# A change to a kernel

A Trainium2 kernel in raw Bass. Each change is traced through the code before it is run; then its result is given, and at the end why.

## The inputs

From the reference program:

~~~python
kernel_name = 'mk_macaron_d1_jaxref_r8_19b785'
_drawn_inputs = setup_inputs
def setup_inputs(seed: int=0):
    np.random.seed(seed)
    _w = jnp.asarray
    def _L0_attn_setup():
        import jax, jax.numpy as jnp
        from jax import lax
        import numpy as np
        D_MODEL, D_INNER, D_STATE, D_CONV, DT_RANK = (128, 256, 16, 4, 64)
        B, L = (2, 128)
        key = jax.random.key(seed)
        ks = jax.random.split(key, 10)
        s = lambda *sh: 1.0 / np.sqrt(sh[0])
        return {'x': jax.random.normal(ks[0], (B, L, D_MODEL), jnp.float32), 'W_in': jax.random.normal(ks[1], (D_MODEL, 2 * D_INNER), jnp.float32) * s(D_MODEL), 'conv_w': jax.random.normal(ks[2], (D_INNER, D_CONV), jnp.float32) * s(D_CONV), 'conv_b': jax.random.normal(ks[3], (D_INNER,), jnp.float32) * 0.1, 'W_x': jax.random.normal(ks[4], (D_INNER, DT_RANK + 2 * D_STATE), jnp.float32) * s(D_INNER), 'W_dt': jax.random.normal(ks[5], (DT_RANK, D_INNER), jnp.float32) * s(DT_RANK), 'b_dt': jax.random.uniform(ks[6], (D_INNER,), jnp.float32, -4.0, -2.0), 'A_log': jnp.log(jnp.broadcast_to(jnp.arange(1, D_STATE + 1, dtype=jnp.float32), (D_INNER, D_STATE))), 'D_param': jnp.ones((D_INNER,), jnp.float32), 'W_out': jax.random.normal(ks[7], (D_INNER, D_MODEL), jnp.float32) * s(D_INNER)}
    _L0_attn_in = _L0_attn_setup()
    def _L0_ffn_setup():
        import jax, jax.numpy as jnp
        import numpy as np
        B, S, H = (2, 128, 128)
        E, F = (8, 512)
        GATE_TEMP = 0.1
        key = jax.random.key(seed)
        ks = jax.random.split(key, 6)
        s_h = 1.0 / np.sqrt(H)
        s_f = 1.0 / np.sqrt(F)
        return {'hidden_states': jax.random.normal(ks[0], (B, S, H), dtype=jnp.float32), 'w_router': jax.random.normal(ks[1], (H, E), dtype=jnp.float32) * s_h, 'w_gating': jax.random.normal(ks[2], (H, E), dtype=jnp.float32) * s_h, 'w_gate': jax.random.normal(ks[3], (E, H, F), dtype=jnp.float32) * s_h, 'w_up': jax.random.normal(ks[4], (E, H, F), dtype=jnp.float32) * s_h, 'w_down': jax.random.normal(ks[5], (E, F, H), dtype=jnp.float32) * s_f}
    _L0_ffn_in = _L0_ffn_setup()
    _d = {'L0_attn_x': _L0_attn_in['x'], 'L0_attn_W_in': _L0_attn_in['W_in'], 'L0_attn_conv_w': _L0_attn_in['conv_w'], 'L0_attn_conv_b': _L0_attn_in['conv_b'], 'L0_attn_W_x': _L0_attn_in['W_x'], 'L0_attn_W_dt': _L0_attn_in['W_dt'], 'L0_attn_b_dt': _L0_attn_in['b_dt'], 'L0_attn_A_log': _L0_attn_in['A_log'], 'L0_attn_D_param': _L0_attn_in['D_param'], 'L0_attn_W_out': _L0_attn_in['W_out'], 'L0_ffn_w_router': _L0_ffn_in['w_router'], 'L0_ffn_w_gating': _L0_ffn_in['w_gating'], 'L0_ffn_w_gate': _L0_ffn_in['w_gate'], 'L0_ffn_w_up': _L0_ffn_in['w_up'], 'L0_ffn_w_down': _L0_ffn_in['w_down']}
    _x0 = _d['L0_attn_x']
    _d['L0_attn_x'] = jax.random.normal(jax.random.fold_in(jax.random.key(seed), 1), (4, 1024, 128), dtype=_x0.dtype)
    del _x0
    return _d
def setup_inputs(seed=0):
    import zlib
    import numpy as np
    out = dict(_drawn_inputs(seed))
    spreads = {'L0_attn_D_param': (1.0, 0.2)}
    factors = {}
    for name, (base, spread) in spreads.items():
        noise = np.random.default_rng([zlib.crc32(name.encode()), seed]).standard_normal(out[name].shape)
        drawn = base * np.exp(spread * noise) if base else spread * noise
        out[name] = jnp.asarray(drawn.astype(out[name].dtype))
    for name, factor in factors.items():
        out[name] = (out[name] * factor).astype(out[name].dtype)
    return out
~~~

## The kernel

This version passes the check below. Parts that the changes do not touch are left out, as marked.

~~~python
from contextlib import ExitStack
import numpy as np
import concourse.bass as bass
from concourse import mybir
ALU = mybir.AluOpType
ACT = mybir.ActivationFunctionType
AX = mybir.AxisListType
F32 = mybir.dt.float32
F32R = mybir.dt.float32r
P = 128
T = 512
NT = 8
SUB = T // P
E = 8
FC = 4
SLOTS = E * FC
NS = 16
RT = 64
LAG = 2
AHEAD = 2
NH = LAG + AHEAD + 1
XR = 5
NA = 3
NG = AHEAD + 1
# ... lines 25 to 31 stand in the diff
NPOS = len(ORDER)
ENDS = (0, NPOS - 1)
POSITION = {kt: p for p, kt in enumerate(ORDER)}
# ... lines 35 to 41 left out
CALM = 1.0
LATEST = 0.3
SIGNAL = {"pe": .14, "v": .12, "a": .15, "p": .1}
# ... lines 45 to 50 stand in the diff
TURN_SUMMED = 1.0
LANDED = 5.5
SETTLED = 2.0
# ... lines 54 to 74 left out
def timetable():
# ... lines 76 to 79 left out
    def step(*what, after=0.0, **work):
        steps.append(what)
        for e, c in work.items():
            clock[e] = max(clock[e], after) + c
            after = clock[e] + SIGNAL[e]
        return after
# ... lines 86 to 107 left out
    def norm(b, what):
# ... lines 109 to 112 left out
        norms[0] += 1
        if what[0] == "x":
            yield from until(loaded_x.get(what[1], 0.0))
# ... lines 116 to 124 stand in the diff
            at = step("ln_quick_x", q, b, after=at, v=.7, a=.9)
        else:
            at = step("ln_sum", q, b, xn["by"], what, after=clock["pe"], a=1.6)
# ... lines 128 to 135 left out
        at = step("ln_t", q, bk, pe=.6)
        xn.update(by=("m_tr", q + 1), lock=False)
# ... lines 138 to 140 left out
        q, b, at = yield from norm(t % XR, ("x", t) if kind == 0 else ("x2", t))
        at = step("p_xh", p, q, b, after=at, a=.52)
        yield from until_v(at + LATEST)
        at = step("p_xl", p, b, after=at, v=.61)
# ... lines 145 to 149 left out
        at = step("p_logits", p, bk, pe=.55, a=1.2)
# ... lines 151 to 153 left out
        at = step("p_max", p, bk[0], after=at, v=.65, p=.5)
# ... lines 155 to 158 left out
        at = step("p_exp", p, after=at, a=3.0)
        at = step("p_norm", p, after=at, p=2.4)
        yield from until_v(at)
        at = step("p_cw", p, after=at, v=.35)
# ... lines 163 to 187 left out
        at = step("cw_t", p, bk, after=at, pe=.15, a=.3)
# ... lines 189 to 196 left out
        at = step("t_tr", p, bk, after=at, pe=.5)
# ... lines 198 to 206 left out
        at = turned_at[p] if p * E + E - 1 in TURNED else weigh(p * E + E - 1)
# ... lines 208 to 215 left out
        q, b, at = yield from norm(t % XR, ("x1", t))
        haste.clear()
        at = step("b_xn", t, q, b, after=at, a=.52)
        yield from until_v(at + LATEST)
        at = step("b_xl", t, q, b, after=at, v=.75)
# ... lines 221 to 245 left out
        at = step("b_x", t, bk, xn["by"], pe=1.75, a=.9)
        step("bc_store", t)
        xn.update(by=("c_bcd", 16 * (t + 1)), lock=False, at=at + 2.0)
        stored.add(t)
        yield from until_v(at + LATEST)
        at = step("b_dtl", t, bk[0], after=at, v=.61)
# ... lines 252 to 259 left out
        at = step("b_soft", t, after=at, a=4.5)
# ... lines 261 to 265 left out
        at = step("b_dx", t, after=at, v=1.2 if t else 2.4)
# ... lines 267 to 330 left out
        at = step("s_yz", t, v=1.17 if t < NT - 1 else 3.5)
# ... lines 332 to 334 left out
        at = step("s_out", t, bk, after=at, pe=1.78)
        put.add(t)
        yield from until_v(at)
        at = step("s_add", t, bk[0], after=at, v=.61)
# ... lines 339 to 399 left out
                side(k)
                clock["pe"] += .3
# ... lines 402 to 416 stand in the diff
    hi_at, split_at = {}, {}
    def high(i):
# ... lines 419 to 428 left out
    def split(i):
        if clock["a"] < clock["pe"] + EASY:
            scalar_splits.add(i)
            at = step("wd_hi", i, a=.31)
        else:
            at = step("wd_hi", i, v=.2)
# ... lines 435 to 443 stand in the diff
        clock["v"] = max(clock["v"], at, sil_at[i]) + .61
        h_at[i] = clock["v"] + SIGNAL["v"]
# ... lines 446 to 448 left out
            low(i - 1)
        side()
# ... lines 451 to 456 stand in the diff
                weigh(nd // FC - 1)
            m = nd + SPLIT
            if m % PAIR == 0 and m in TURNED_SLOTS:
                split_at[m] = split(m)
# ... lines 461 to 466 left out
            if nd % SLOTS == 0:
# ... lines 468 to 511 left out
        self.engine, self.passed = engine, {}
    def wait_ge(self, sem, value):
        if self.passed.get(id(sem), 0) < value:
            self.passed[id(sem)] = value
            self.engine.wait_ge(sem, value)
def macaron_program(nc, x, W_in, conv_w, conv_b, W_x, W_dt, b_dt, A_log, D_param, W_out,
                    w_router, w_gating, w_gate, w_up, w_down, const, out):
    xf = x.rearrange("b (t j p) d -> (b t) p j d", t=2, j=SUB)
    of = out.rearrange("b (t j p) d -> (b t) p j d", t=2, j=SUB)
    steps, scalar_weighs, scalar_rounds, scalar_splits = timetable()
    with ExitStack() as ctx:
        def sb(name, shape, dt=F32):
            return ctx.enter_context(nc.sbuf_tensor(name, shape, dt))
        WG = sb("WG", [P, 2, E, T], F32R)
        WU = sb("WU", [P, 2, E, T], F32R)
        WD = sb("WD", [P, E, FC, P])
# ... lines 528 to 532 left out
        CON = sb("CON", [P, P])
# ... lines 534 to 538 left out
        XT = sb("XT", [P, XR, SUB, P])
        XN = sb("XN", [P, SUB, P])
# ... lines 541 to 543 left out
        XH = sb("XH", [P, 2, 2, T], F32R)
        YE = sb("YE", [P, 2, SUB, P])
        at_hb = nc.sbuf_base
        HB = sb("HB", [P, NH, T])
        HL = nc.alloc_sbuf_tensor_at("HL", [P, NH, T], F32R, offset=at_hb)
# ... lines 549 to 552 left out
        nm = sb("nm", [P, SUB])
        sums = sb("sums", [P, SUB])
        squares = sb("squares", [P, SUB])
        mean = sb("mean", [P, SUB])
        stats = sb("stats", [P, SUB, 6])
        mv = sb("mv", [P, SUB, 2])
# ... lines 559 to 564 stand in the diff
        z2 = sb("z2", [P, SUB, 3, 2])
        zz = sb("zz", [P, SUB, 3])
        CW = sb("CW", [P, 2, SUB, E])
# ... lines 568 to 571 left out
        BC = XN[:, :, :].rearrange("p j d -> p (j d)")
# ... lines 573 to 581 left out
        PS = ctx.enter_context(nc.psum_tensor("PS", [P, 8, T], F32))
        ident = CON[:, 0:P]
        S = {}
        for n in ("c_small c_con c_wr c_acc c_y0 c_y1 c_bcd c_dt o_x init w_hi w_lo dv "
# ... lines 586 to 592 stand in the diff
        for t in range(NT):
            S[f"c_x{t}"] = ctx.enter_context(nc.semaphore(f"c_x{t}"))
        for e in range(E):
# ... lines 596 to 598 left out
        def f32(ap):
            return ap.bitcast(F32)
        def bank(b):
            return PS[:, NG + 4 + b, :]
        stI = DA[:, 0, 0, 0:T]
        stT = DA[:, 0, 1, 192:448]
        def stage(e, k):
            return (HS[:, 0, k, 0:T], HS[:, 1, k, 0:T], HS[:, 2, k, 0:T], DX[:, 1, k, 0:T])[e % 4]
        def gate(i):
            return PS[:, i % NG, :]
        def up(i):
            return PS[:, NG + i % 2, :]
# ... lines 611 to 619 stand in the diff
        def buffer(g):
            return YE[:, BUFFERED.index(g) % 2, :, :]
        def flat(ap):
            return ap.rearrange("p j d -> p (j d)")
# ... lines 624 to 641 left out
        def wait_high_free(eng, i):
            n = TURNED_SLOTS[i]
            if n >= HI_RING:
                eng.wait_ge(S["m_dn"], [k for k in TURNED_SLOTS if TURNED_SLOTS[k] == n - HI_RING][0] + 1)
        def wait_weights_free(eng, i):
            n = TURNED_SLOTS[i]
            if n >= 2 * PAIR:
                eng.wait_ge(S["m_dn"], [k for k in TURNED_SLOTS if TURNED_SLOTS[k] == n - PAIR - 1][0] + 1)
# ... lines 650 to 681 left out
        def wait_x(eng, what):
# ... lines 683 to 691 left out
        def _(sy):
            wt = Waits(sy)
            def w_load(e):
                if e >= 4:
                    wt.wait_ge(S["w_lo"], 2 * (e - 4) + 1)
                sy.dma_start(stage(e, 0), w_gate[e]).then_inc(S[f"c_wg{e}"], 16)
                if e >= 4:
# ... lines 699 to 705 stand in the diff
            sy.dma_start(WR[:, 0:E], w_router).then_inc(S["c_wr"], 16)
            sy.dma_start(WR[:, E:2 * E], w_gating).then_inc(S["c_wr"], 16)
            sy.dma_start(WD[:, 0, :, :], w_down[0].rearrange("(c p) n -> p c n", p=P)).then_inc(S["c_wd0"], 16)
            for e in range(4):
                if e:
                    w_load(e)
                sy.dma_start(XT[:, e + 1, :, :], xf[e + 1]).then_inc(S[f"c_x{e + 1}"], 16)
            nout = 0
            for s in steps:
                if s[0] == "w_load":
                    w_load(s[1])
                elif s[0] == "small_load":
                    for dst, src in ((stI, W_in), (WX[:, :, :], W_x.rearrange("(k p) n -> p k n", p=P)),
# ... lines 719 to 722 left out
                        sy.dma_start(dst, src).then_inc(S["c_small"], 16)
                    for dst, v in ((cb_t, conv_b), (bdt_t, b_dt), (d_t, D_param)):
                        for k in range(2):
                            sy.dma_start(dst[:, k:k + 1], v.rearrange("(k p o) -> k p o", p=P, o=1)[k]).then_inc(S["c_small"], 16)
                elif s[0] == "bc_store":
# ... lines 728 to 731 left out
                    sy.dma_start(BCD[t % 2].rearrange("k n l -> (k n) l"), BC[RT:96, :]).then_inc(S["c_bcd"], 16)
                elif s[0] == "bc_load":
                    m = s[1]
                    t, n = divmod(m, NS)
                    wt.wait_ge(S["c_bcd"], 16 * (t + 1))
# ... lines 737 to 740 left out
                elif s[0] == "cw_store":
                    k = turned_back(s[1]) - 1
                    wt.wait_ge(S["a_ct"], k + 1)
                    sy.dma_start(CWD[k], LR[0:SUB * E, :]).then_inc(S["c_ct"], 16)
                elif s[0] == "cw_load":
# ... lines 746 to 750 left out
                    sy.dma_start(buffer(g), rows.broadcast_to([P, SUB, P])).then_inc(S[rows_loads(g)[0]], 16)
                elif s[0] == "x_load":
                    t = s[1]
                    if t >= XR:
                        wt.wait_ge(S["o_x"], 16 * (t - XR + 1))
                    sy.dma_start(XT[:, t % XR, :, :], xf[t]).then_inc(S[f"c_x{t}"], 16)
                elif s[0] == "out":
                    t = s[1]
                    if nout:
                        wt.wait_ge(S["o_x"], 16 * nout)
                    if POSITION[1, t] < NPOS - 1:
                        wait_position(wt, POSITION[1, t])
# ... lines 763 to 771 stand in the diff
        def _(pe):
            wt = Waits(pe)
            quick = {}
            def three(o, w, m, low, sem):
                pe.matmul(o, w[0], m[0], start=True, stop=False)
                pe.matmul(o, w[1], m[0], start=False, stop=False)
                wt.wait_ge(S[low[0]], low[1])
                pe.matmul(o, w[0], m[1], start=False, stop=True).then_inc(S[sem], 1)
            def idle_product():
                pe.matmul(PS[:, NG + 3, :], HB[:, 0, 0:P], HB[:, 0, :], start=True, stop=True)
            wt.wait_ge(S["init"], 1)
            for _ in range(WARM):
                idle_product()
# ... lines 785 to 804 stand in the diff
                    wt.wait_ge(S["v_xl"], p + 1)
                    wt.wait_ge(S["v_wr"], 1)
# ... lines 807 to 812 stand in the diff
                    e, c = divmod(r, FC)
                    wt.wait_ge(S["w_lo"], 2 * e + 1)
                    wt.wait_ge(S["a_xh"], p + 1)
                    if i >= NG:
                        wt.wait_ge(S["a_sil"], i - NG + 1)
                    cols = slice(c * P, (c + 1) * P)
                    three(gate(i), (WG[:, 0, e, cols], WG[:, 1, e, cols]), (XH[:, p % 2, 0, :], XH[:, p % 2, 1, :]),
                          ("v_xl", p + 1), "m_g")
                elif k == "first":
                    i = s[1]
                    p, r = divmod(i, SLOTS)
                    e, c = divmod(r, FC)
                    wt.wait_ge(S["w_lo"], 2 * e + 2)
                    wt.wait_ge(S["a_xh"], p + 1)
# ... lines 827 to 831 left out
                elif k == "down":
# ... lines 833 to 840 left out
                    if g in TURNED:
# ... lines 842 to 846 left out
                        pe.matmul(turned(g), W[:, 0, c % PAIR, :], high, start=c == 0, stop=False)
                        wt.wait_ge(S["v_wd"], pair(i) + 1)
                        pe.matmul(turned(g), W[:, 1, c % PAIR, :], high, start=False, stop=False)
# ... lines 850 to 865 stand in the diff
                    wt.wait_ge(S["v_cw"], p + 1)
                    pe.transpose(bank(b)[0:SUB * E, 0:P], CW[:, p % 2, :, :].rearrange("p j e -> p (j e)"), ident).then_inc(S["m_ct"], 1)
# ... lines 868 to 892 left out
                elif k == "b_dt":
# ... lines 894 to 898 left out
                    pe.matmul(bank(b), WT[:, 1, j * P:(j + 1) * P], DTI, start=False, stop=True).then_inc(S["m_wt"], 1)
                elif k == "s_out":
# ... lines 901 to 903 left out
                    for j in range(SUB):
                        for c in range(2):
                            z = pe.matmul(bank(b)[:, j * P:(j + 1) * P], Y[:, t % 2, c, j * P:(j + 1) * P], WO[:, c, :],
                                          start=c == 0, stop=c == 1)
                    z.then_inc(S["m_wo"], 1)
        @block.vector
        def _(v):
# ... lines 911 to 916 stand in the diff
            dv = 0
            def own(z):
                nonlocal dv
                z.then_inc(S["dv"], 1)
# ... lines 921 to 931 stand in the diff
                    wt.wait_ge(S["dv"], dv)
                    for j in range(SUB):
                        z = v.bn_aggr(mv[:, j, :], stats[:, j, :])
                    own(z)
                    wt.wait_ge(S["dv"], dv)
# ... lines 937 to 951 stand in the diff
                elif k == "p_max":
                    _, p, b = s
                    wt.wait_ge(S["a_lr"], p + 1)
                    if p:
                        wt.wait_ge(S["p_sub"], p)
                    v.transpose(LT[:, :, :].rearrange("p j r -> p (j r)"), LR[:, :]).then_inc(S["v_lt"], 1)
                    wt.wait_ge(S["v_lt"], p + 1)
                    own(v.tensor_tensor(LT[:, :, 0:16], LT[:, :, 0:16], LT[:, :, 16:32], ALU.add))
                    wt.wait_ge(S["dv"], dv)
                    v.tensor_reduce(mx[:, :, :], LT[:, :, 0:16].rearrange("p j (g e) -> p j g e", g=2), AX.X, ALU.max
                                    ).then_inc(S["v_mx"], 1)
                elif k == "p_cw":
                    p = s[1]
                    wt.wait_ge(S["p_sm"], p + 1)
                    own(v.reciprocal(sm[:, :], sm[:, :]))
                    wt.wait_ge(S["dv"], dv)
                    v.scalar_tensor_tensor(out=CW[:, p % 2, :, :], in0=lg[:, :, 2, :], scalar=0.5,
                                               in1=sm[:, :].unsqueeze(2).broadcast_to([P, SUB, E]), op0=ALU.mult, op1=ALU.mult).then_inc(S["v_cw"], 1)
                elif k == "acc" and s[1] in TURNED:
                    g = s[1]
                    sem, loads = rows_loads(g)
                    wt.wait_ge(S["m_dn"], FC * (g + 1))
# ... lines 974 to 977 left out
                    v.tensor_tensor(to, turned(g), flat(buffer(g)), ALU.mult).then_inc(S["v_ye"], 1)
# ... lines 979 to 983 left out
                elif k == "t_add":
# ... lines 985 to 988 left out
                    v.tensor_tensor(X, X, bank(b), ALU.add).then_inc(S["v_at"], 1)
                elif k == "h_hi" and s[1] not in scalar_rounds:
# ... lines 991 to 993 left out
                    v.tensor_copy(HI[:, TURNED_SLOTS[i] % HI_RING, :], HB[:, i % NH, :]).then_inc(S["v_hh"], 1)
# ... lines 995 to 999 left out
                elif k == "wd_hi" and s[1] not in scalar_splits:
# ... lines 1001 to 1003 left out
                    wt.wait_ge(S[f"c_wd{i // FC % E}"], 16)
                    v.tensor_copy(WDS[:, pair(i) % 2, 0], WD[:, i // FC % E, c:c + PAIR, :]).then_inc(S["v_wh"], 1)
                elif k == "wd_lo":
# ... lines 1007 to 1009 left out
                    v.tensor_tensor(WDS[:, pair(i) % 2, 1], WD[:, i // FC % E, c:c + PAIR, :], f32(WDS[:, pair(i) % 2, 0]),
                                    ALU.subtract).then_inc(S["v_wd"], 1)
                elif k == "acc" and s[1] not in scalar_weighs:
                    g = s[1]
                    p, e = divmod(g, E)
                    last = g == LAST_EXPERT
                    if not last:
                        wt.wait_ge(S["m_dn"], FC * (g + 1))
                    wt.wait_ge(S["v_cw"], p + 1)
                    if e == E - 1 and p in ENDS:
                        wt.wait_ge(S["c_acc"], 16 * added(g))
                        if p in TURNS:
# ... lines 1022 to 1028 stand in the diff
                            if last:
                                z.then_inc(S["v_end"], 1)
                        if not last:
                            z.then_inc(S["v_ye"], 1)
                    else:
                        wait_buffer(wt, g)
                        v.tensor_tensor(buffer(g), expert(g), CW[:, p % 2, :, e].unsqueeze(2).broadcast_to([P, SUB, P]),
                                        ALU.mult).then_inc(S["v_ye"], 1)
                elif k == "first":
                    i = s[1]
                    H = HB[:, i % NH, :]
                    wt.wait_ge(S["a_sil"], i + 1)
                    wt.wait_ge(S["m_u"], i + 1)
                    v.tensor_tensor(H, up(i), H, ALU.mult).then_inc(S["v_h"], 1)
                elif k == "w_split":
                    e = s[1]
                    for kk in s[2]:
                        W = (WG, WU)[kk]
                        wt.wait_ge(S["w_hi"], 2 * e + kk + 1)
                        wt.wait_ge(S[f"c_w{'gu'[kk]}{e}"], 16)
                        v.tensor_tensor(W[:, 1, e, :], stage(e, kk), f32(W[:, 0, e, :]), ALU.subtract).then_inc(S["w_lo"], 1)
                elif k == "r_split":
                    wt.wait_ge(S["c_wr"], 32)
                    own(v.tensor_copy(WRH[:, 0, 0:16], WR[:, :]))
                    wt.wait_ge(S["dv"], dv)
                    v.tensor_tensor(WRH[:, 0, 16:32], WR[:, :], f32(WRH[:, 0, 0:16]), ALU.subtract)
                    v.tensor_copy(WRH[:, 1, 0:16], f32(WRH[:, 0, 0:16]))
                    v.tensor_tensor(WRH[:, 1, 16:32], f32(WRH[:, 0, 0:16]), f32(WRH[:, 0, 0:16]), ALU.subtract).then_inc(S["v_wr"], 1)
                elif k == "set":
                    kk = s[1]
                    wt.wait_ge(S["c_small"], 16 * NSMALL)
                    if kk < 2:
                        hi, lo, src = ((WI[:, 0, :], WI[:, 1, :], stI), (WT[:, 0, :], WT[:, 1, :], stT))[kk]
                        own(v.tensor_copy(hi, src))
                        wt.wait_ge(S["dv"], dv)
                        v.tensor_tensor(lo, src, f32(hi), ALU.subtract)
                    else:
                        wt.wait_ge(S["a_neg"], 1)
                        v.tensor_scalar(aneg[:, :, :], aneg[:, :, :], -1.0, None, ALU.mult).then_inc(S["v_mset"], 1)
                elif k == "b_xl":
# ... lines 1069 to 1071 left out
                    wt.wait_ge(S["m_tr"], q + 1)
                    v.tensor_tensor(RM[:, 1, :], bank(b), f32(RM[:, 0, :]), ALU.subtract).then_inc(S["v_rm"], 1)
# ... lines 1074 to 1085 left out
                elif k == "b_conv":
# ... lines 1087 to 1091 left out
                        wt.wait_ge(S["v_cv"], 6 * t + 2 * (q - 1) + j + 1)
                    v.scalar_tensor_tensor(out=y, in0=xs[:, q:q + T], scalar=cw_t[:, j, q:q + 1], in1=y, op0=ALU.mult,
                                           op1=ALU.add).then_inc(S["v_cv"], 1)
# ... lines 1095 to 1100 stand in the diff
                elif k == "b_dx":
                    t = s[1]
                    dt, dx = XS[:, t % 2, :, 3:3 + T], DX[:, t % 2, :, 0:T]
# ... lines 1104 to 1111 left out
                    v.tensor_tensor(dx, dt, Y[:, t % 2, :, :], ALU.mult).then_inc(S["v_dx"], 1)
                elif k == "b_dtl":
                    _, t, b = s
                    wt.wait_ge(S["a_dbl"], 2 * t + 2)
                    v.tensor_tensor(DTI[RT:2 * RT, :], bank(b)[0:RT, :], f32(DTI[0:RT, :]), ALU.subtract).then_inc(S["v_bc"], 1)
                elif k == "s_b":
# ... lines 1118 to 1128 left out
                    v.tensor_tensor(HS[:, m % HR, :, 0:w], rows.unsqueeze(1).broadcast_to([P, 2, w]), DX[:, t % 2, :, 0:w],
                                    ALU.mult).then_inc(S["v_db"], 1)
                elif k == "s_scan":
# ... lines 1132 to 1139 left out
                    v.tensor_tensor_scan(H, DA[:, m % NA, j, 0:w], H, car[:, j, n:n + 1] if t % 2 else 0.0,
                                         ALU.mult, ALU.add).then_inc(S["v_sc"], 1)
                elif k == "s_hc":
# ... lines 1143 to 1147 left out
                    v.tensor_tensor(H, BCB[:, m % BR, 1, :].unsqueeze(1).broadcast_to([P, 2, T]), H, ALU.mult).then_inc(S["v_hc"], 1)
                elif k == "s_yz":
                    t = s[1]
                    y = Y[:, t % 2, :, :]
                    for j in range(2):
                        wt.wait_ge(S[f"c_y{j}"], 16 * min(NS * (t + 1), NT * NS - LAST))
# ... lines 1154 to 1161 left out
                    v.tensor_tensor(y, y, SZ[:, t % 2, :, :], ALU.mult).then_inc(S["v_yz"], 1)
                elif k == "s_add":
# ... lines 1164 to 1166 left out
                    v.tensor_tensor(X, X, bank(b), ALU.add).then_inc(S["v_x2"], 1)
        @block.scalar
        def _(a):
            wt = Waits(a)
            quick = 0
            for s in steps:
                k = s[0]
                if k == "w_split":
                    e = s[1]
                    for kk in s[2]:
# ... lines 1177 to 1186 stand in the diff
                elif k == "ln_sum":
                    _, q, b, at, what = s
                    wait_x(wt, what)
                    wait_count(wt, at)
                    for j in range(SUB):
                        z = a.activation(XN[:, j, :], XT[:, b, j, :], ACT.Copy, accum_out=sums[:, j:j + 1])
                    z.then_inc(S["a_sum"], 1)
                elif k == "ln_square":
                    _, q, b = s
                    wt.wait_ge(S["a_sum"], q)
                    a.activation(mean[:, :], sums[:, :], ACT.Copy, scale=-1.0 / P).then_inc(S["a_mean"], 1)
# ... lines 1198 to 1201 left out
                elif k == "ln_x":
                    _, q, b = s
                    wt.wait_ge(S["p_nm"], q)
                    for j in range(SUB):
                        z = a.activation(XN[:, j, :], XT[:, b, j, :], ACT.Identity, bias=nm[:, j:j + 1], scale=rs[:, j:j + 1])
                    z.then_inc(S["a_xn"], 1)
                elif k == "p_xh":
                    _, p, q, b = s
                    wt.wait_ge(S["m_tr"], q + 1)
                    if p >= 2:
                        wt.wait_ge(S["m_u"], (p - 1) * SLOTS)
                        wt.wait_ge(S["m_lg"], p - 1)
                    a.activation(XH[:, p % 2, 0, :], bank(b), ACT.Copy).then_inc(S["a_xh"], 1)
# ... lines 1215 to 1304 left out
                elif k == "b_soft":
# ... lines 1306 to 1311 left out
                    a.activation(dx, dx, ACT.Ln, bias=1.0).then_inc(S["a_soft"], 1)
# ... lines 1313 to 1332 left out
                elif k == "s_car":
# ... lines 1334 to 1336 left out
                    a.activation(car[:, :, n], HS[:, m % HR, :, T], ACT.Copy).then_inc(S["a_car"], 1)
        @block.gpsimd
        def _(gp):
            wt = Waits(gp)
            quick = 0
            pl = 0
            def own(z):
                nonlocal pl
                z.then_inc(S["pl"], 1)
                pl += 1
            def after_own():
                wt.wait_ge(S["pl"], pl)
            for s in steps:
                k = s[0]
                if k == "ln_quick":
# ... lines 1352 to 1361 stand in the diff
                    wt.wait_ge(S["v_mx"], p + 1)
                    if p:
                        wt.wait_ge(S["v_cw"], p)
                    gp.tensor_tensor(lg[:, :, 0:2, :], l4, mx[:, :, :].unsqueeze(3).broadcast_to([P, SUB, 2, E]),
                                     ALU.subtract).then_inc(S["p_sub"], 1)
                elif k == "p_norm":
                    p = s[1]
                    wt.wait_ge(S["a_exp"], p + 1)
                    own(gp.tensor_tensor(lg[:, :, 2, :], lg[:, :, 0, :], lg[:, :, 1, :], ALU.mult))
                    after_own()
                    own(gp.tensor_tensor(z4[:, :, :, :], lg[:, :, :, 0:4], lg[:, :, :, 4:8], ALU.add))
                    after_own()
                    own(gp.tensor_tensor(z2[:, :, :, :], z4[:, :, :, 0:2], z4[:, :, :, 2:4], ALU.add))
                    after_own()
                    own(gp.tensor_tensor(zz[:, :, :], z2[:, :, :, 0], z2[:, :, :, 1], ALU.add))
                    after_own()
                    own(gp.tensor_tensor(sm[:, :], zz[:, :, 0], zz[:, :, 1], ALU.mult))
                    after_own()
                    own(gp.tensor_scalar(sm[:, :], sm[:, :], EPS_CW, 0.0, ALU.mult, ALU.add))
                    after_own()
                    gp.tensor_tensor(sm[:, :], sm[:, :], zz[:, :, 2], ALU.add).then_inc(S["p_sm"], 1)
# ... lines 1383 to 1393 stand in the diff
                    p, e = divmod(g, E)
                    if g not in BY_TRANSFER:
                        continue
# ... lines 1397 to 1402 left out
                    to = AT[:, :].rearrange("p (j d) -> p j d", j=SUB) if g in TURNED else XT[:, ORDER[p][1] % XR, :, :]
                    gp.dma_start(to, buffer(g), accum_op=ALU.add).then_inc(S["c_acc"], 16)
                elif k == "b_add":
# ... lines 1406 to 1408 left out
                    gp.dma_start(XS[:, t % 2, :, 3:3 + T], DX[:, t % 2, :, 0:T], accum_op=ALU.add).then_inc(S["c_dt"], 16)
                elif k == "s_hc":
# ... lines 1411 to 1417 left out
                    for j in range(2):
                        if m:
                            wt.wait_ge(S[f"c_y{j}"], 16 * m)
                        gp.dma_start(Y[:, t % 2, j, :], HS[:, m % HR, j, 0:T], accum_op=ALU.add).then_inc(S[f"c_y{j}"], 16)
# ... lines 1422 to 1425 left out
    return np.eye(P, dtype=np.float32)
# ... lines 1427 to 1442 left out
~~~

## The check

Each version is built for the chip and then run in the instruction-level simulator with its race detector on. The run must end, and the outputs must be finite and agree with the reference within bounds. A version can fail by a data race, a semaphore race, a deadlock, NaN or inf, wrong values, a read of memory that it has not written, or a refusal by the build. The simulator fills memory that was never written with NaN and refuses most reads of bytes that still belong to an earlier tile. The race detector takes semaphore waits and drains, with what follows from them, as order. Queue order serves between TensorE's matmuls and transposes, except in the row-tile case below; on another engine it does not order a compute instruction's write after an earlier compute instruction's read, whatever the distance. It also counts as data races, when nothing orders them, two engines on one PSUM bank and 32-partition quadrant, reads included; two matmuls from different row tiles of one tiling mode into one bank and quadrant; and two Pool instructions in which different Q7 cores both read or both write the same 16 partitions, the cores being counted from each operand's start partition. A wait on an engine's compute instruction covers its earlier compute instructions. Most reads of SBUF or PSUM bytes last written under another tensor's name are refused, padding included.

## Change 1, to the kernel above

~~~diff
--- before.py
+++ after.py
@@ -25,7 +25,7 @@
 NB = 4 - NG
 HR = 4
 BR = 3
-WARM = 5
+WARM = 4
 EPS_LN = 1e-5
 EPS_CW = 1e-9
 ORDER = [(0, 0), (0, 1), (0, 2), (0, 3), (1, 0), (0, 4), (1, 1), (0, 5), (1, 2), (0, 6), (0, 7), (1, 3), (1, 4), (1, 5), (1, 6), (1, 7)]
@@ -45,6 +45,7 @@
 BURST = 2
 HURRY = 0
 QUICK = [("x2", NT - 1)]
+FIRST_BY_VECTOR = (1, 2, 3)
 SPARE = 1.0
 SUMMED_LATE = 8
 SUMMED_LAST = 4.5
@@ -116,9 +117,9 @@
         yield from rows_of_x()
         yield from calm()
         if q == 0:
-            at = step("ln_quick", q, b, None, what, after=4.0, v=1.5, p=1.2)
+            at = step("ln_first", b, after=3.5, v=1.2, a=.2)
+            at = step("ln_first_x", b, after=at, v=1.0, a=.5)
             yield "first"
-            at = step("ln_quick_x", q, b, after=at, v=.7, a=.9)
         elif what in QUICK:
             at = step("ln_quick", q, b, xn["by"], what, after=clock["pe"], v=1.5, p=1.2)
             yield from until_v(at)
@@ -402,15 +403,18 @@
     opening = prep(0)
     while next(opening) != "first":
         clock["pe"] += .2
-    step("w_split", 0, (0,), a=.6, v=.7)
-    step("r_split", v=.6)
+    step("w_high", 0, a=.6)
     while next(opening) != "inputs":
         clock["pe"] += .2
+    step("w_low", 0, v=.7)
+    step("r_split", v=.6)
     step("w_split", 0, (1,), a=.6, v=.7)
     sil_at, h_at = {}, {}
+    def gate_of(i):
+        at = step("first_g", i, after=sil_at.get(i - NG, 0.0), pe=.69)
+        sil_at[i] = step("silu", i, after=at, a=.52)
     for i in range(AHEAD):
-        at = step("first_g", i, pe=.69)
-        sil_at[i] = step("silu", i, after=at, a=.52)
+        gate_of(i)
     streams["prep"] = opening
     total = NPOS * SLOTS
     nd = 0
@@ -435,9 +439,8 @@
         return at
     for i in range(total):
         p, r = divmod(i, SLOTS)
-        if i + AHEAD < total:
-            at = step("first_g", i + AHEAD, after=sil_at.get(i + AHEAD - NG, 0.0), pe=.69)
-            sil_at[i + AHEAD] = step("silu", i + AHEAD, after=at, a=.52)
+        if i + AHEAD < total and i + AHEAD != FC:
+            gate_of(i + AHEAD)
             side()
         fill(sil_at[i])
         at = step("first", i, after=h_at.get(i - 2, 0.0), pe=.69)
@@ -451,6 +454,8 @@
         if i >= LAG:
             step("down", i - LAG, after=h_at[i - LAG], pe=.7 if i - LAG in TURNED_SLOTS else .9)
             nd += 1
+            if i + AHEAD == FC:
+                gate_of(i + AHEAD)
             if nd // FC - 1 in WEIGHED_LATER and nd % FC == WEIGHED_LATER[nd // FC - 1]:
                 if nd % SLOTS // FC == 1:
                     finish("prep")
@@ -559,6 +564,7 @@
         rs = sb("rs", [P, SUB])
         ve = sb("ve", [P, SUB])
         mhalf = sb("mhalf", [P, SUB])
+        eps = sb("eps", [P, 1])
         lg = sb("lg", [P, SUB, 3, E])
         mx = sb("mx", [P, SUB, 2])
         z4 = sb("z4", [P, SUB, 3, 4])
@@ -586,7 +592,7 @@
                   "m_ct m_at a_ct a_hh v_hh a_wd v_wh v_hl v_wd v_ts v_at c_ct c_cw0 c_cw1 m_g m_u m_dn m_tr m_lg m_win m_wx m_wt m_wo m_end v_end "
                   "a_ye a_sil a_sum a_mean a_sq a_xn a_car a_lr a_xh a_exp a_neg a_rmh a_win a_tap a_yc a_dbl a_abs a_relu a_sexp a_soft a_yd a_da "
                   "v_h v_mx v_norm v_cw v_ye v_mset v_rm v_halo v_cv v_bc v_db v_sc v_hc v_yz v_x2 v_dt v_dx v_y v_wr v_lt v_xl v_ve v_nm v_xn "
-                  "p_ve p_rs p_nm p_sub p_sm pl").split():
+                  "c_x0b v_mv a_sd v_x0 v_xh p_ve s_rs p_nm p_sub p_sm pl").split():
             S[n] = ctx.enter_context(nc.semaphore(n))
         for b in range(BR):
             S[f"c_bc{b}"] = ctx.enter_context(nc.semaphore(f"c_bc{b}"))
@@ -611,9 +617,10 @@
         def expert(g):
             return PS[:, NG + 2 + g % 2, :].rearrange("p (j d) -> p j d", j=SUB)
         LAST_EXPERT = NPOS * E - 1
+        CUT = SUB - 1
         def part(g, j):
-            if g == LAST_EXPERT and j >= SUB // 2:
-                return PS[:, (NPOS * SLOTS - 3) % NG, (j - SUB // 2) * P:(j - SUB // 2 + 1) * P]
+            if g == LAST_EXPERT and j >= CUT:
+                return PS[:, (NPOS * SLOTS - 3) % NG, (j - CUT) * P:(j - CUT + 1) * P]
             return expert(g)[:, j, :]
         def turned(g):
             return PS[:, NG + 2 + g % 2, :]
@@ -699,7 +706,8 @@
                     wt.wait_ge(S["w_lo"], 2 * (e - 4) + 2)
                 sy.dma_start(stage(e, 1), w_up[e]).then_inc(S[f"c_wu{e}"], 16)
                 sy.dma_start(WD[:, e, :, :], w_down[e].rearrange("(c p) n -> p c n", p=P)).then_inc(S[f"c_wd{e}"], 16)
-            sy.dma_start(XT[:, 0, :, :], xf[0]).then_inc(S["c_x0"], 16)
+            sy.dma_start(XT[:, 0, 0:2, :], xf[0][:, 0:2, :]).then_inc(S["c_x0"], 16)
+            sy.dma_start(XT[:, 0, 2:4, :], xf[0][:, 2:4, :]).then_inc(S["c_x0b"], 16)
             sy.dma_start(stage(0, 0), w_gate[0]).then_inc(S["c_wg0"], 16)
             sy.dma_start(CON[:, :], const).then_inc(S["c_con"], 16)
             sy.dma_start(stage(0, 1), w_up[0]).then_inc(S["c_wu0"], 16)
@@ -763,9 +771,9 @@
                         sy.dma_start(of[t], XT[:, t % XR, :, :]).then_inc(S["o_x"], 16)
                         nout += 1
                     else:
-                        for h in range(2):
-                            wt.wait_ge(S["v_end"], 2 * h + 2)
-                            sy.dma_start(of[t][:, 2 * h:2 * h + 2, :], XT[:, t % XR, 2 * h:2 * h + 2, :]).then_inc(S["o_x"], 16)
+                        for j0, j1 in ((0, CUT), (CUT, SUB)):
+                            wt.wait_ge(S["v_end"], j1)
+                            sy.dma_start(of[t][:, j0:j1, :], XT[:, t % XR, j0:j1, :]).then_inc(S["o_x"], 16)
                             nout += 1
             wt.wait_ge(S["o_x"], 16 * nout)
         @block.tensor
@@ -785,20 +793,27 @@
             for s in steps:
                 if s[0] == "ln_quick_x":
                     quick[s[1]] = len(quick) + 1
+            opened = 0
             for s in steps:
                 k = s[0]
                 if k == "ln_t":
                     _, q, (b, at) = s
                     wait_count(wt, at)
+                    wt.wait_ge(S["c_con"], 16)
+                    if q == 0:
+                        for j in FIRST_BY_VECTOR:
+                            wt.wait_ge(S["v_x0"], j)
+                            pe.transpose(bank(b)[:, j * P:(j + 1) * P], XN[:, j, :], ident)
+                        wt.wait_ge(S["a_xn"], 1)
+                        pe.transpose(bank(b)[:, 0:P], XN[:, 0, :], ident).then_inc(S["m_tr"], 1)
+                        idle_product()
+                        continue
                     wt.wait_ge(S["a_xn"], q + 1)
-                    wt.wait_ge(S["c_con"], 16)
                     for j in range(SUB):
                         if j == 2 and q in quick:
                             wt.wait_ge(S["v_xn"], quick[q])
                         z = pe.transpose(bank(b)[:, j * P:(j + 1) * P], XN[:, j, :], ident)
                     z.then_inc(S["m_tr"], 1)
-                    if q == 0:
-                        idle_product()
                 elif k == "p_logits":
                     _, p, (b, at) = s
                     wait_count(wt, at)
@@ -807,6 +822,21 @@
                     for h in range(2):
                         z = pe.matmul(bank(b)[0:32, :], WRH[:, h, :], XH[:, p % 2, h, :], start=h == 0, stop=h == 1)
                     z.then_inc(S["m_lg"], 1)
+                elif k == "first_g" and s[1] < NG:
+                    opened += 1
+                    if opened < NG:
+                        continue
+                    wt.wait_ge(S["w_hi"], 1)
+                    wt.wait_ge(S["a_xh"], 1)
+                    wt.wait_ge(S["v_xh"], 1)
+                    for i in range(NG):
+                        pe.matmul(gate(i), WG[:, 0, 0, i * P:(i + 1) * P], XH[:, 0, 0, :], start=True, stop=False)
+                    wt.wait_ge(S["v_xl"], 1)
+                    for i in range(NG):
+                        pe.matmul(gate(i), WG[:, 0, 0, i * P:(i + 1) * P], XH[:, 0, 1, :], start=False, stop=False)
+                    wt.wait_ge(S["w_lo"], 1)
+                    for i in range(NG):
+                        pe.matmul(gate(i), WG[:, 1, 0, i * P:(i + 1) * P], XH[:, 0, 0, :], start=False, stop=True).then_inc(S["m_g"], 1)
                 elif k == "first_g":
                     i = s[1]
                     p, r = divmod(i, SLOTS)
@@ -850,16 +880,23 @@
                         wt.wait_ge(S["v_hl"], TURNED_SLOTS[i] + 1)
                         pe.matmul(turned(g), W[:, 0, c % PAIR, :], HL[:, i % NH, :], start=False, stop=c == FC - 1).then_inc(S["m_dn"], 1)
                         continue
-                    if g == LAST_EXPERT:
-                        wt.wait_ge(S["a_sil"], NPOS * SLOTS - 2)
-                    firsts, lasts = ((0, SUB // 2), (SUB // 2 - 1, SUB - 1)) if g == LAST_EXPERT else ((0,), (SUB - 1,))
-                    for j in range(SUB):
+                    if g < LAST_EXPERT:
+                        for j in range(SUB):
+                            z = pe.matmul(part(g, j), HB[:, i % NH, j * P:(j + 1) * P], WD[:, e, c, :],
+                                          start=c == 0 and j == 0, stop=c == FC - 1 and j == SUB - 1)
+                        z.then_inc(S["m_dn"], 1)
+                        continue
+                    wt.wait_ge(S["a_sil"], NPOS * SLOTS - 2)
+                    for j in range(CUT):
                         z = pe.matmul(part(g, j), HB[:, i % NH, j * P:(j + 1) * P], WD[:, e, c, :],
-                                      start=c == 0 and j in firsts, stop=c == FC - 1 and j in lasts)
-                        if g == LAST_EXPERT and c == FC - 1 and j in lasts:
-                            z.then_inc(S["m_end"], 1)
-                    if g < LAST_EXPERT or c < FC - 1:
-                        z.then_inc(S["m_dn"], 1)
+                                      start=c == 0 and j == 0, stop=c == FC - 1 and j == CUT - 1)
+                    if c == FC - 1:
+                        z.then_inc(S["m_end"], 1)
+                        for k in range(FC):
+                            for j in range(CUT, SUB):
+                                z = pe.matmul(part(g, j), HB[:, (i - c + k) % NH, j * P:(j + 1) * P], WD[:, e, k, :],
+                                              start=k == 0 and j == CUT, stop=k == FC - 1 and j == SUB - 1)
+                        z.then_inc(S["m_end"], 1)
                 elif k == "cw_t":
                     _, p, (b, at) = s
                     wait_count(wt, at)
@@ -911,6 +948,7 @@
             wt = Waits(v)
             quick = 0
             v.memset(HB[:, 0, :], 0.0).then_inc(S["init"], 1)
+            v.memset(eps[:, :], EPS_LN).then_inc(S["init"], 1)
             v.memset(mhalf[:, :], -0.5).then_inc(S["init"], 1)
             v.memset(DA[:, :, :, T], 1.0).then_inc(S["init"], 1)
             v.memset(DX[:, :, :, T], 0.0).then_inc(S["init"], 1)
@@ -921,11 +959,45 @@
                 dv += 1
             for s in steps:
                 k = s[0]
-                if k == "ln_quick":
+                if k == "ln_first":
+                    b = s[1]
+                    wt.wait_ge(S["c_x0"], 16)
+                    for j in range(SUB):
+                        if j == 2:
+                            wt.wait_ge(S["c_x0b"], 16)
+                        z = v.bn_stats(stats[:, j, :], XT[:, b, j, :])
+                        if j % 2:
+                            own(z)
+                        if j == 2:
+                            wt.wait_ge(S["dv"], 1)
+                            for k in range(2):
+                                v.bn_aggr(mv[:, k, :], stats[:, k, :])
+                    wt.wait_ge(S["dv"], dv)
+                    for j in range(2, SUB):
+                        z = v.bn_aggr(mv[:, j, :], stats[:, j, :])
+                    z.then_inc(S["v_mv"], 1)
+                elif k == "ln_first_x":
+                    b = s[1]
+                    wt.wait_ge(S["a_sd"], 1)
+                    v.reciprocal(rs[:, :], ve[:, :]).then_inc(S["s_rs"], 1)
+                    wt.wait_ge(S["s_rs"], 1)
+                    wt.wait_ge(S["v_mv"], 1)
+                    v.scalar_tensor_tensor(out=nm[:, :], in0=mv[:, :, 0], scalar=-1.0, in1=rs[:, :], op0=ALU.mult,
+                                           op1=ALU.mult).then_inc(S["v_nm"], 1)
+                    for j in FIRST_BY_VECTOR:
+                        v.tensor_scalar(XN[:, j, :], XT[:, b, j, :], mv[:, j, 0:1], rs[:, j:j + 1], ALU.subtract, ALU.mult
+                                        ).then_inc(S["v_x0"], 1)
+                elif k == "w_low":
+                    wt.wait_ge(S["w_hi"], 1)
+                    v.tensor_tensor(WG[:, 1, 0, :], stage(0, 0), f32(WG[:, 0, 0, :]), ALU.subtract).then_inc(S["w_lo"], 1)
+                elif k == "p_xh" and s[1] == 0:
+                    b = s[3]
+                    wt.wait_ge(S["m_tr"], 1)
+                    v.tensor_copy(XH[:, 0, 0, T // 2:T], bank(b)[:, T // 2:T]).then_inc(S["v_xh"], 1)
+                elif k == "ln_quick":
                     _, q, b, at, what = s
                     wait_x(wt, what)
-                    if q:
-                        wt.wait_ge(S["p_rs"], q)
+                    wt.wait_ge(S["s_rs"], q)
                     for j in range(SUB):
                         z = v.bn_stats(stats[:, j, :], XT[:, b, j, :])
                     own(z)
@@ -937,15 +1009,14 @@
                     v.tensor_scalar(ve[:, :], mv[:, :, 1], EPS_LN, None, ALU.add).then_inc(S["v_ve"], 1)
                 elif k == "ln_quick_x":
                     _, q, b = s
-                    wt.wait_ge(S["p_rs"], q + 1)
-                    if q:
-                        wt.wait_ge(S["a_xn"], q)
-                        wt.wait_ge(S["m_tr"], q)
-                        wt.wait_ge(S["c_bcd"], 16 * NT)
+                    wt.wait_ge(S["s_rs"], q + 1)
+                    wt.wait_ge(S["a_xn"], q)
+                    wt.wait_ge(S["m_tr"], q)
+                    wt.wait_ge(S["c_bcd"], 16 * NT)
                     quick += 1
                     v.scalar_tensor_tensor(out=nm[:, :], in0=mv[:, :, 0], scalar=-1.0, in1=rs[:, :], op0=ALU.mult,
                                            op1=ALU.mult).then_inc(S["v_nm"], 1)
-                    wt.wait_ge(S["v_nm"], quick)
+                    wt.wait_ge(S["v_nm"], quick + 1)
                     for j in range(2, SUB):
                         z = v.tensor_scalar(XN[:, j, :], XT[:, b, j, :], rs[:, j:j + 1], nm[:, j:j + 1], ALU.mult, ALU.add)
                     z.then_inc(S["v_xn"], 1)
@@ -1022,7 +1093,7 @@
                             wt.wait_ge(S["v_at"], turned_back(p))
                         for j in range(SUB):
                             if last:
-                                wt.wait_ge(S["m_end"], j // 2 + 1)
+                                wt.wait_ge(S["m_end"], 1 + (j >= CUT))
                             X = XT[:, ORDER[p][1] % XR, j, :]
                             z = v.scalar_tensor_tensor(out=X, in0=part(g, j), scalar=CW[:, p % 2, j, e:e + 1], in1=X,
                                                        op0=ALU.mult, op1=ALU.add)
@@ -1095,6 +1166,8 @@
                 elif k == "p_xl":
                     _, p, b = s
                     wt.wait_ge(S["a_xh"], p + 1)
+                    if p == 0:
+                        wt.wait_ge(S["v_xh"], 1)
                     if p >= 2:
                         wt.wait_ge(S["m_u"], (p - 1) * SLOTS)
                     v.tensor_tensor(XH[:, p % 2, 1, :], bank(b), f32(XH[:, p % 2, 0, :]), ALU.subtract).then_inc(S["v_xl"], 1)
@@ -1177,10 +1250,25 @@
                         W = (WG, WU)[kk]
                         wt.wait_ge(S[f"c_w{'gu'[kk]}{e}"], 16)
                         a.activation(W[:, 0, e, :], stage(e, kk), ACT.Copy).then_inc(S["w_hi"], 1)
+                elif k == "w_high":
+                    wt.wait_ge(S["c_wg0"], 16)
+                    a.activation(WG[:, 0, 0, :], stage(0, 0), ACT.Copy).then_inc(S["w_hi"], 1)
+                elif k == "ln_first":
+                    wt.wait_ge(S["init"], 2)
+                    wt.wait_ge(S["v_mv"], 1)
+                    a.activation(ve[:, :], mv[:, :, 1], ACT.Sqrt, bias=eps[:, :]).then_inc(S["a_sd"], 1)
+                elif k == "ln_first_x":
+                    b = s[1]
+                    wt.wait_ge(S["v_nm"], 1)
+                    a.activation(XN[:, 0, :], XT[:, b, 0, :], ACT.Identity, bias=nm[:, 0:1], scale=rs[:, 0:1]).then_inc(S["a_xn"], 1)
+                elif k == "p_xh" and s[1] == 0:
+                    b = s[3]
+                    wt.wait_ge(S["m_tr"], 1)
+                    a.activation(XH[:, 0, 0, 0:T // 2], bank(b)[:, 0:T // 2], ACT.Copy).then_inc(S["a_xh"], 1)
                 elif k == "ln_quick_x":
                     _, q, b = s
                     quick += 1
-                    wt.wait_ge(S["v_nm"], quick)
+                    wt.wait_ge(S["v_nm"], quick + 1)
                     for j in range(2):
                         z = a.activation(XN[:, j, :], XT[:, b, j, :], ACT.Identity, bias=nm[:, j:j + 1], scale=rs[:, j:j + 1])
                     z.then_inc(S["a_xn"], 1)
@@ -1352,10 +1440,9 @@
                     q = s[1]
                     quick += 1
                     wt.wait_ge(S["v_ve"], quick)
-                    wt.wait_ge(S["init"], 4)
-                    if q:
-                        wt.wait_ge(S["a_xn"], q)
-                    gp.tensor_tensor(rs[:, :], ve[:, :], mhalf[:, :], ALU.pow).then_inc(S["p_rs"], 1)
+                    wt.wait_ge(S["init"], 5)
+                    wt.wait_ge(S["a_xn"], q)
+                    gp.tensor_tensor(rs[:, :], ve[:, :], mhalf[:, :], ALU.pow).then_inc(S["s_rs"], 1)
                 elif k == "p_max":
                     _, p, b = s
                     l4 = LT[:, :, 0:16].rearrange("p j (g e) -> p j g e", g=2)
@@ -1383,11 +1470,11 @@
                 elif k == "ln_square":
                     _, q, b = s
                     wt.wait_ge(S["a_sq"], q)
-                    wt.wait_ge(S["init"], 4)
+                    wt.wait_ge(S["init"], 5)
                     gp.tensor_scalar(ve[:, :], squares[:, :], 1.0 / P, EPS_LN, ALU.mult, ALU.add).then_inc(S["p_ve"], 1)
                     wt.wait_ge(S["p_ve"], q)
-                    gp.tensor_tensor(rs[:, :], ve[:, :], mhalf[:, :], ALU.pow).then_inc(S["p_rs"], 1)
-                    wt.wait_ge(S["p_rs"], q + 1)
+                    gp.tensor_tensor(rs[:, :], ve[:, :], mhalf[:, :], ALU.pow).then_inc(S["s_rs"], 1)
+                    wt.wait_ge(S["s_rs"], q + 1)
                     gp.tensor_tensor(nm[:, :], mean[:, :], rs[:, :], ALU.mult).then_inc(S["p_nm"], 1)
                 elif k == "acc":
                     g = s[1]
~~~

### Trace

1. Hunks in order.
- `WARM` 5→4; new `FIRST_BY_VECTOR = (1, 2, 3)`.
- Timetable: q == 0 uses `ln_first`, `ln_first_x`; `w_split(0,(0,))` becomes `w_high` and `w_low`; `r_split` moves later; `gate_of(FC)` is deferred behind a `down`.
- New SBUF `eps` [P,1]; new semaphores `c_x0b v_mv a_sd v_x0 v_xh`; `p_rs` renamed `s_rs`.
- `part`: cut of the last expert moves to `CUT = 3`.
- Sync: the x0 load is split in two (`c_x0`, `c_x0b`); the last store is split at CUT.
- PE: `ln_t` for q == 0; batched `first_g` for i < NG into `gate(0..2)`; last expert `down` reordered, its `m_dn` increments dropped.
- Vector: `eps` memset; `ln_first`, `ln_first_x`, `w_low`, `p_xh` for p = 0 (reads `bank(b)[:, 256:512]`); `v_nm` counts +1; `m_end` wait; `p_xl` waits `v_xh`.
- Scalar: `w_high`, `ln_first` (Sqrt), `ln_first_x`, `p_xh` for p = 0 (reads `bank(b)[:, 0:256]`).
- GpSimd: `init` 4→5, `s_rs`.

2. Constants. AHEAD = 2, NG = 3, NB = 1, NH = 5, FC = 4, SLOTS = 32, NPOS = 16, total = 512, LAST_EXPERT = 127. `PS` is [128, 8, 512] fp32, so each middle index is one 2 KiB bank. `bank(b) = PS[:, NG + 4 + b, :]` is bank 7 for b = 0. `gate(i)` uses banks 0–2, `up` 3–4, `expert` 5–6.

3. `init` counts. The vector memsets increment in order: HB (1), eps (2), mhalf (3), DA (4), DX (5). Scalar `ln_first` waits `init` 2 before reading `eps` as bias, which is the eps memset. GpSimd waits 5, covering `mhalf`. PE waits 1 for HB. Other `init` waits, if any, lie in the lines left out. The printed ones agree with the new count.

4. Vector `ln_first`. j = 0, 1: `bn_stats` after `c_x0` 16, which covers `XT[:, 0, 0:2]`; `own` at j = 1 makes dv = 1. j = 2: waits `c_x0b` 16, `bn_stats`, then waits `dv` 1 and aggregates `stats[:, 0]`, `stats[:, 1]`. This is the first `own` on the engine, since `r_split` comes after `ln_first`, so value 1 is the j = 1 instruction. The inner `for k in range(2)` rebinds `k`, but the branch is already chosen and `k = s[0]` resets it next trip. Each read of `stats` follows a wait.

5. Sqrt and reciprocal. Scalar waits `v_mv` 1, which covers all four `bn_aggr`, and writes `ve = Sqrt(var + eps)`, `a_sd` 1. `eps[:, :]` is a [128,1] fp32 SBUF pointer bias, a legal form. Vector waits `a_sd` 1, writes `rs = 1/ve`, `s_rs` 1, waits on it, and writes `nm = -mean·rs`, `v_nm` 1. `XN[:, 1..3] = (x − mean)·rs`, `v_x0` 1, 2, 3; both pointer scalars are fp32. Scalar writes `XN[:, 0]` after `v_nm` 1, `a_xn` 1. Its read of `XT[:, 0, 0]` follows `c_x0` through the chain v_nm ← vector's wait. `s_rs` stands at 1 after q = 0, as `p_rs` did, and `v_nm` gets one extra, matched by `quick + 1` on both engines: the single remaining quick norm waits for 2.

6. PE `ln_t`, q = 0. j = 1 waits `v_x0` 1, j = 2 waits 2, j = 3 waits 3; these are the counts of step 5. Then `a_xn` 1 and the transpose of slice 0, which carries `m_tr` 1. The Trainium skill, "TensorE: Matmul & The Clock Gate", states that matmuls complete in program order, so this increment covers all four writes into bank 7.

7. `p_xh` for p = 0. The step is `("p_xh", p, q, b)`, so `s[3]` is the same b on both engines. The lines:
- Scalar: `wt.wait_ge(S["m_tr"], 1)`, then `a.activation(XH[:, 0, 0, 0:T // 2], bank(b)[:, 0:T // 2], ACT.Copy).then_inc(S["a_xh"], 1)`.
- Vector: `wt.wait_ge(S["m_tr"], 1)`, then `v.tensor_copy(XH[:, 0, 0, T // 2:T], bank(b)[:, T // 2:T]).then_inc(S["v_xh"], 1)`.
Both new branches stand before the general `p_xh` branch or replace its absence, so both are emitted. Columns 0–255 are bytes 0–1023 and columns 256–511 bytes 1024–2047 of bank 7, each on all 128 partitions, so all four quadrants are shared.

8. Does any wait order the two reads? The vector's earlier waits: `init` none, `c_x0`, `c_x0b`, `dv`, `a_sd` 1, `s_rs`, `v_mv`, `m_tr` 1. Through `m_tr` it knows scalar's `a_xn` 1. `a_xh` is first waited on in `p_xl`, after the copy. The scalar's earlier waits: `init` 2, `v_mv`, `v_nm` 1, `c_wg0`, `m_tr` 1, through which it knows `v_x0` 3. It does not wait on `v_xh`. Between "first" and this step the timetable places `w_high` and `ln_t`; `w_low` and `r_split` come after "inputs". Both instructions are released by the same `m_tr` increment and neither precedes the other. The Trainium skill, "PSUM — Partial Sum Buffer", states that a ScalarE read and a VectorE read of one bank and quadrant collide even at disjoint columns, and the check counts two engines on one bank and quadrant as a data race, reads included. The passing version avoided this: only scalar read the bank in `p_xh`, and `p_xl` read it after `a_xh`. This is a PSUM bank conflict on every schedule.

9. Batched `first_g`. i = 0, 1 are counted and skipped; i = 2, issued in trip 0 of the main loop before `first` 0, emits all nine matmuls. Scalar `silu` 0 and 1 would stall on `m_g` until then; scalar's `w_high` and `a_xh` precede them. `w_split(0,(1,))` also precedes them. Vector `w_low` waits `w_hi` 1 and precedes the loop. No cycle shows. Each group has its own bank 0, 1, 2, with `start=True` once; the terms hi·hi, hi·lo, lo·hi match `three`. `w_low` reads `stage(0, 0)` after `w_hi` 1, which follows `c_wg0`.

10. Deferred gate. At i = 2, `i + AHEAD == FC`, so `gate_of(4)` is emitted after `down` 0, inside `i >= LAG`; order of `m_g` counts stays 0,1,2,3,4,5.

11. Last expert. i = 508..511; HB slots 508 % 5 = 3, 4, 0, 1, all distinct, and no later slot index exists to overwrite them. j = 0..2 go to bank 6 (127 % 2 = 1), j = 3 to bank 509 % 3 = 2 after `a_sil` 510. `m_end` 1 covers j < 3, 2 covers j = 3; vector waits `1 + (j >= CUT)`; stores wait `v_end` 3 and 4. Before, `m_dn` reached 511, now 508. The lines that could wait above 508 are partly left out.

12. Weighing. The unordered pair of reads of bank 7 in step 8 occurs at position 0, at the start of the run, and does not depend on timing. It ranks above a possible hang on `m_dn` at the very end. The forecast is a data race, the PSUM bank conflict between scalar and vector `p_xh` for p = 0.

Verdict before the run: it fails with a data race (chance of passing: 4 in 100).

### Result

The version failed with a data race.

~~~text
PsumBankConflict: PSUM bank conflict (core 0): Activation READ(PS) and the earlier DVE READ(PS) both use PSUM bank 7, partitions 0-31, and nothing orders them: the earlier instruction is DVE instruction #19 and engine Activation is only synchronized with DVE instructions through #18.
Prior Instruction I-7489 : DVE TensorCopy wait:S[m_tr]>=1 out=[dt.float32r@XH_set+256:[[2048, 128], [1, 256]]] in=[dt.float32@PS_set+3840:[[4096, 128], [1, 256]]]  update:S[v_xh]++1
Current Instruction I-11490 : ACT Activation wait:S[m_tr]>=1 out=[dt.float32r@XH_set:[[2048, 128], [1, 256]]] in=[dt.float32@PS_set+3584:[[4096, 128], [1, 256]], 0, 1, 0] func=ActivationFunctionType.Copy  update:S[a_xh]++1
~~~

## Trying a fix

Step 8 found this fault: `S[m_tr]>=1` alone releases both instructions, the Activation read (`PS_set+3584`) and the earlier DVE TensorCopy (`PS_set+3840`, #19) of bank 7. Activation is synchronized only through DVE #18. An order is missing; making DVE wait on `a_xh` supplies it and keeps both halves.

~~~diff
--- before.py
+++ after.py
@@ -994,4 +994,5 @@
                     b = s[3]
                     wt.wait_ge(S["m_tr"], 1)
+                    wt.wait_ge(S["a_xh"], 1)
                     v.tensor_copy(XH[:, 0, 0, T // 2:T], bank(b)[:, T // 2:T]).then_inc(S["v_xh"], 1)
                 elif k == "ln_quick":
~~~

The scalar read completes before `a_xh` reaches 1, so the vector copy of bank 7 follows it. `p_xl` already reads later on the vector engine. No count changes, and the scalar `p_xh` needs only `m_tr`, so no cycle arises. The remaining risk is a fault hidden so far, in left-out waits or in the last expert's `m_dn` total; ring arithmetic suggests 508 is enough, which leaves passing likely. Chance of passing: 85 in 100.

The patched version passed the check.

The run confirms that the wait on `a_xh` orders the vector copy after the scalar read; the patched version was not run on a chip. The patch cures the fault and gives up only the overlap of the two reads of bank 7. Another place to mend is the scalar `p_xh` branch, with a wait on `v_xh` 1 instead (not run). The forecast's doubt about `m_dn` 508 rested on left-out waits; this run ended without a deadlock.

## Why change 1 failed

The deciding rule comes from the check and from the Trainium skill, "PSUM — Partial Sum Buffer": two engines may not use one PSUM bank and quadrant unordered, reads and disjoint columns included. Before the change the vector read the bank in `p_xl`, only after `a_xh`.

A chip would likely be harmed (not run): one increment releases both reads, and that page reports `PSUM_COLLISION`, status 1004, with mostly wrong data for colliding readers.

The trace in hindsight. Steps 7 and 8 decided it. Step 8's account of what precedes `p_xh` rested partly on left-out timetable lines; the message bears it out, since counting the vector's instructions (5 memsets, 4 `bn_stats`, 4 `bn_aggr`, `reciprocal`, `nm`, 3 `tensor_scalar`) makes the third `v_x0` write the last one that ScalarE is ordered after. Step 4's "first `own`" rested on the same lines. Steps 3 and 11 left doubts about unseen waits on `init` and on `m_dn` above 508 (127 × 4). The patched version changes neither count and ran to its end in the simulator, so neither causes a deadlock there.

To carry over. When a change splits one PSUM evacuation between ScalarE and VectorE by columns, work out the bank and quadrant of each part. If they coincide, look for a wait, or a chain of waits, that orders one engine's read after the other's; a shared wait on the matmul that filled the bank orders neither read.
